# Attention phase: drain of the last group given its own PSUM banks, and the residual-norm, transpose and gating steps reordered on TensorE, ScalarE and VectorE for steps without a main pair

A Trainium2 kernel in raw Bass, reviewed for correctness before it was run.

## The reference

~~~python
import numpy as np
import jax
import jax.numpy as jnp
def _softmax(x, axis=-1):
    return jax.nn.softmax(x, axis=axis)
def _gelu(x):
    return jax.nn.gelu(x, approximate=True)
def _silu(x):
    return jax.nn.silu(x)
def _sigmoid(x):
    return jax.nn.sigmoid(x)
def _layernorm(x, axis=-1, eps=1e-05):
    m = jnp.mean(x, axis=axis, keepdims=True)
    v = jnp.var(x, axis=axis, keepdims=True)
    return (x - m) / jnp.sqrt(v + eps)
def _scatter_add(tgt, idx, src, axis=0):
    return tgt.at[idx].add(src)
def _segment_sum(src, seg, n):
    return jax.ops.segment_sum(src, seg, n)
kernel_name = 'mk_seq_postln_d1_jaxref_r8_5776bb'
def setup_inputs(seed: int=0):
    np.random.seed(seed)
    _w = jnp.asarray
    def _L0_attn_setup():
        import jax, jax.numpy as jnp
        import numpy as np
        EMBED_DIM = 128
        VALUE_DIM = 256
        NUM_HEADS = 8
        KEY_DIM = EMBED_DIM // NUM_HEADS
        HEAD_DIM = VALUE_DIM // NUM_HEADS
        EPS = 1e-05
        B, S = (2, 256)
        def _xavier(k, shape, gain):
            a = gain * np.sqrt(6.0 / (shape[0] + shape[1]))
            return jax.random.uniform(k, shape, jnp.float32, -a, a)
        def _rel_pos(slen):
            lin = jnp.linspace(0.0, 1.0, KEY_DIM // 2)
            angle = jnp.repeat(1.0 / 10000.0 ** lin, 2)
            decay = jnp.log1p(-2.0 ** (-5.0 - jnp.arange(NUM_HEADS, dtype=jnp.float32)))
            idx = jnp.arange(slen, dtype=jnp.float32)
            sin = jnp.sin(idx[:, None] * angle[None, :])
            cos = jnp.cos(idx[:, None] * angle[None, :])
            diff = idx[:, None] - idx[None, :]
            m = jnp.where(diff[None] >= 0, jnp.exp(diff[None] * decay[:, None, None]), 0.0)
            m = m / jnp.sqrt(m.sum(-1, keepdims=True))
            return (sin, cos, m)
        def _rotate_every_two(x):
            x1 = x[..., ::2]
            x2 = x[..., 1::2]
            return jnp.stack((-x2, x1), axis=-1).reshape(x.shape)
        key = jax.random.key(seed)
        ks = jax.random.split(key, 6)
        g = 2.0 ** (-2.5)
        return {'x': jax.random.normal(ks[0], (B, S, EMBED_DIM), jnp.float32), 'wq': _xavier(ks[1], (EMBED_DIM, EMBED_DIM), g), 'wk': _xavier(ks[2], (EMBED_DIM, EMBED_DIM), g), 'wv': _xavier(ks[3], (EMBED_DIM, VALUE_DIM), g), 'wg': _xavier(ks[4], (EMBED_DIM, VALUE_DIM), g), 'wo': _xavier(ks[5], (VALUE_DIM, EMBED_DIM), 1.0)}
    _L0_attn_in = _L0_attn_setup()
    def _L0_ffn_setup():
        import jax, jax.numpy as jnp
        import numpy as np
        E = 8
        H = 128
        F = 128
        K = 2
        B, T = (2, 128)
        key = jax.random.key(seed)
        k1, k2, k3, k4 = jax.random.split(key, 4)
        return {'hidden_states': jax.random.normal(k1, (B, T, H), dtype=jnp.float32), 'router_weight': jax.random.normal(k2, (E, H), dtype=jnp.float32), 'gate_up_proj': jax.random.normal(k3, (E, 2 * F, H), dtype=jnp.float32), 'down_proj': jax.random.normal(k4, (E, H, F), dtype=jnp.float32)}
    _L0_ffn_in = _L0_ffn_setup()
    _d = {'L0_attn_x': _L0_attn_in['x'], 'L0_attn_wq': _L0_attn_in['wq'], 'L0_attn_wk': _L0_attn_in['wk'], 'L0_attn_wv': _L0_attn_in['wv'], 'L0_attn_wg': _L0_attn_in['wg'], 'L0_attn_wo': _L0_attn_in['wo'], 'L0_ffn_router_weight': _L0_ffn_in['router_weight'], 'L0_ffn_gate_up_proj': _L0_ffn_in['gate_up_proj'], 'L0_ffn_down_proj': _L0_ffn_in['down_proj']}
    _x0 = _d['L0_attn_x']
    _d['L0_attn_x'] = jax.random.normal(jax.random.fold_in(jax.random.key(seed), 1), (8, 1024, 128), dtype=_x0.dtype)
    del _x0
    return _d
def reference(L0_attn_x, L0_attn_wq, L0_attn_wk, L0_attn_wv, L0_attn_wg, L0_attn_wo, L0_ffn_router_weight, L0_ffn_gate_up_proj, L0_ffn_down_proj):
    def _L0_attn_ref(x, wq, wk, wv, wg, wo):
        import jax, jax.numpy as jnp
        import numpy as np
        EMBED_DIM = 128
        VALUE_DIM = 256
        NUM_HEADS = 8
        KEY_DIM = EMBED_DIM // NUM_HEADS
        HEAD_DIM = VALUE_DIM // NUM_HEADS
        EPS = 1e-05
        B, S = (2, 256)
        def _xavier(k, shape, gain):
            a = gain * np.sqrt(6.0 / (shape[0] + shape[1]))
            return jax.random.uniform(k, shape, jnp.float32, -a, a)
        def _rel_pos(slen):
            lin = jnp.linspace(0.0, 1.0, KEY_DIM // 2)
            angle = jnp.repeat(1.0 / 10000.0 ** lin, 2)
            decay = jnp.log1p(-2.0 ** (-5.0 - jnp.arange(NUM_HEADS, dtype=jnp.float32)))
            idx = jnp.arange(slen, dtype=jnp.float32)
            sin = jnp.sin(idx[:, None] * angle[None, :])
            cos = jnp.cos(idx[:, None] * angle[None, :])
            diff = idx[:, None] - idx[None, :]
            m = jnp.where(diff[None] >= 0, jnp.exp(diff[None] * decay[:, None, None]), 0.0)
            m = m / jnp.sqrt(m.sum(-1, keepdims=True))
            return (sin, cos, m)
        def _rotate_every_two(x):
            x1 = x[..., ::2]
            x2 = x[..., 1::2]
            return jnp.stack((-x2, x1), axis=-1).reshape(x.shape)
        b, s, _ = x.shape
        sin, cos, mask = _rel_pos(s)
        q = x @ wq
        k = x @ wk * KEY_DIM ** (-0.5)
        v = x @ wv
        g = x @ wg
        q = q.reshape(b, s, NUM_HEADS, KEY_DIM).transpose(0, 2, 1, 3)
        k = k.reshape(b, s, NUM_HEADS, KEY_DIM).transpose(0, 2, 1, 3)
        qr = q * cos + _rotate_every_two(q) * sin
        kr = k * cos + _rotate_every_two(k) * sin
        vr = v.reshape(b, s, NUM_HEADS, HEAD_DIM).transpose(0, 2, 1, 3)
        qk = jnp.einsum('bhik,bhjk->bhij', qr, kr) * mask[None]
        denom = jnp.clip(jnp.abs(jax.lax.stop_gradient(qk).sum(-1, keepdims=True)), 1.0, None)
        qk = qk / denom
        out = jnp.einsum('bhij,bhjd->bihd', qk, vr)
        out = out * jax.lax.rsqrt(jnp.mean(out * out, axis=-1, keepdims=True) + EPS)
        out = out.reshape(b, s, VALUE_DIM)
        out = jax.nn.silu(g) * out
        return out @ wo
    def _L0_ffn_ref(hidden_states, router_weight, gate_up_proj, down_proj):
        import jax, jax.numpy as jnp
        import numpy as np
        E = 8
        H = 128
        F = 128
        K = 2
        B, T = (2, 128)
        b, t, h_dim = hidden_states.shape
        h = hidden_states.reshape(-1, h_dim)
        logits = h @ router_weight.T
        probs = jax.nn.softmax(logits, axis=-1)
        top_v, top_i = jax.lax.top_k(probs, K)
        top_v = top_v / top_v.sum(axis=-1, keepdims=True)
        combine = (jax.nn.one_hot(top_i, E, dtype=top_v.dtype) * top_v[..., None]).sum(axis=1)
        combine = combine.T
        def body(acc, xs):
            gu, dp, w = xs
            gate, up = jnp.split(h @ gu.T, 2, axis=-1)
            out = jax.nn.silu(gate) * up @ dp.T
            return (acc + w[:, None] * out, None)
        acc0 = jnp.zeros_like(h)
        final, _ = jax.lax.scan(body, acc0, (gate_up_proj, down_proj, combine))
        return final.reshape(b, t, h_dim)
    x = L0_attn_x
    x = _layernorm(x + _L0_attn_ref(x, L0_attn_wq, L0_attn_wk, L0_attn_wv, L0_attn_wg, L0_attn_wo), axis=-1)
    x = _layernorm(x + _L0_ffn_ref(x, L0_ffn_router_weight, L0_ffn_gate_up_proj, L0_ffn_down_proj), axis=-1)
    return x
_drawn_inputs = setup_inputs
def setup_inputs(seed=0):
    import zlib
    import numpy as np
    out = dict(_drawn_inputs(seed))
    spreads = {}
    factors = {}
    for name, (base, spread) in spreads.items():
        noise = np.random.default_rng([zlib.crc32(name.encode()), seed]).standard_normal(out[name].shape)
        drawn = base * np.exp(spread * noise) if base else spread * noise
        out[name] = jnp.asarray(drawn.astype(out[name].dtype))
    for name, factor in factors.items():
        out[name] = (out[name] * factor).astype(out[name].dtype)
    return out
~~~

## The kernel before

This version passed the check below.

Parts that the change does not touch are left out, as marked.

~~~python
from contextlib import ExitStack
import numpy as np
import concourse.bass as bass
from concourse import mybir
F32 = mybir.dt.float32
F32R = mybir.dt.float32r
BF16 = mybir.dt.bfloat16
I32 = mybir.dt.int32
ALU = mybir.AluOpType
ACT = mybir.ActivationFunctionType
AX_X = mybir.AxisListType.X
ds = bass.ds
B, S, D = 8, 1024, 128
H, KD, HD = 8, 16, 32
V = H * HD
HA = HD + 1
E, F = 8, 128
P = 128
POS = S // P
PAIRS = POS // 2
NPAIR = B * PAIRS
GROUPS = NPAIR // 2
GT = 4 * P
NCH = B * POS
EPS = 1e-5
RSQRT_MAGIC = float(0x5F3759DF)
NEWTON_LINKS = 2 + 3 * 3 + 1
LN_STATS, LN_COMBINE = 4, 6
C_ID, C_TRI, C_DECAY = 0, 128, 256
C_GAMMA = C_DECAY + H * HA
C_EVEN, C_ODD = C_GAMMA + 1, C_GAMMA + 2
C_GUARD = C_ODD + 1
C_IDX = C_GUARD + POS * H
C_END = C_IDX + E
# ... lines 35 to 69 left out
class Chain:
    def __init__(self, eng, sem, base):
        self.eng, self.sem, self.base, self.n = eng, sem, base, 0
    def step(self, ins):
        self.n += 1
        ins.then_inc(self.sem, 1)
    def wait(self):
        wait(self.eng, self.sem, self.base + self.n)
    def __call__(self, ins):
        self.step(ins)
        self.wait()
def newton_rsqrt(v, n, x, y, t, scale):
    if n == 0:
        return v.tensor_scalar(t.bitcast(I32), x.bitcast(I32), 1, None, ALU.logical_shift_right)
# ... lines 84 to 105 left out
ROUTE_BEST, ROUTE_SECOND, ROUTE_WEIGHTS = 6, 6, 6
ROUTE_LINKS = ROUTE_BEST + ROUTE_SECOND + ROUTE_WEIGHTS
ROUTED_EARLY = GROUPS - 2
def route(dve, link, part, lg, idx, t, exp_done=None):
    n = lg.shape[-1] // E
    def table(x):
# ... lines 112 to 134 left out
def setup(nc, sb, sem, args, T):
# ... lines 136 to 144 left out
    with nc.Block() as block:
        @block.sync
        def _(sp):
            sp.dma_start(T["consts"][:], args["consts"]).then_inc(ld, 16)
            sp.dma_start(T["wall"][:], args["wall"]).then_inc(loads[0], 16)
            sp.dma_start(T["rw"][:], args["rw"]).then_inc(loads[1], 16)
            sp.dma_start(T["wo"][:], args["wo"]).then_inc(loads[2], 16)
            sp.dma_start(T["rotary"][:], args["rotary"]).then_inc(loads[3], 16)
            sp.wait_ge(ld, 16)
# ... lines 154 to 156 left out
        def _(act):
            act.wait_ge(loads[0], 16)
            act.activation(T["wall_hi"][:], T["wall"][:], ACT.Copy).then_inc(part, 1)
            act.wait_ge(loads[3], 16)
            for n, name in enumerate(("cos", "sin")):
                act.activation(rotary_of(name, 0), rotary(n), ACT.Copy).then_inc(queries_done, 1)
            act.wait_ge(queries_done, 2)
        @block.gpsimd
        def _(pool):
            for n in range(PAIRS):
                pool.memset(T["v32"][n][:, :, :, HD:HA], 1.0).then_inc(ones, 1)
                pool.memset(T["v_hi"][n][:, :, :, HD:HA], 1.0).then_inc(ones, 1)
                pool.memset(T["v_lo"][n][:, :, :, HD:HA], 0.0).then_inc(ones, 1)
            pool.memset(T["minus_half"][:], -0.5).then_inc(ones, 1)
            pool.wait_ge(ones, 3 * PAIRS + 1)
        @block.vector
        def _(dve):
# ... lines 174 to 179 left out
            dve.tensor_tensor(T["rw_lo"][:, 0:E], T["rw"][:], T["rw_hi"][:, 0:E].bitcast(F32),
                              ALU.subtract).then_inc(done, 1)
            dve.wait_ge(part, 1)
            dve.tensor_tensor(T["wall_lo"][:], T["wall"][:], T["wall_hi"][:].bitcast(F32),
                              ALU.subtract).then_inc(done, 1)
            dve.wait_ge(loads[3], 16)
            kscale = T["rotary"][:, 2 * POS * KD:].rearrange("p (o h i) -> p o h i", o=1, i=1
                                                             ).broadcast_to([P, POS, H, KD])
            for n, name in enumerate(("cos", "sin")):
                dve.tensor_tensor(rotary_of(name, 1), rotary(n), kscale, ALU.mult).then_inc(tables_done, 1)
            dve.wait_ge(tables_done, 2)
            dve.wait_ge(done, 5)
def attention(nc, st, sb, ps, sem, args, T):
# ... lines 193 to 251 left out
    RMS_SUM = 3
    RMS_LINKS = RMS_SUM + NEWTON_LINKS
    LN_LINKS = 1 + LN_STATS + LN_COMBINE
    def steps(eng, body, between=None):
# ... lines 256 to 258 left out
            body(1, pp)
        with eng.Fori(2, B - 1) as b:
            for pp in range(PAIRS):
                body(b, pp)
        for pp in range(PAIRS):
            body(B - 1, pp)
        for pp in range(PAIRS + 1):
            body(B, pp)
            if between:
                between(pp)
    def tail(b, pp):
        g = 2 * b + pp // 2
        if pp % 2 == 0:
            return g - 1, g - 2, g - 3
        return g - 1, g - 2
    def kv_before(b, pp):
        return (POS - 1) * b + min(2 * max(pp, 0), POS - 1)
    with nc.Block() as block:
        @block.sync
        def _(sp):
            def body(b, pp):
                n = PAIRS * b + pp
                if within(n + 3, NPAIR):
                    j = (pp + 1) % 2
                    wait(sp, xhi_done, n + 2)
                    wait(sp, xlo_done, n + 2)
                    sp.dma_start(xT[j][:], args["xT"][:, ds((n + 3) * 2 * P, 2 * P)]).then_inc(xT_loaded[j], 16)
                if within(n, NPAIR) and pp % 2 == 1:
                    g = 2 * b + pp // 2
                    wait(sp, ln_chain, LN_LINKS * (g - 2) + 1)
                    sp.dma_start(x_tok[pp // 2 % 2][:],
                                 args["x"][ds(g * GT, GT), :].rearrange("(c p) d -> p c d", p=P)
                                 ).then_inc(x_tok_loaded[pp // 2 % 2], 16)
            steps(sp, body)
        @block.tensor
        def _(pe):
# ... lines 295 to 299 left out
                x = slice(c * P, (c + 1) * P)
                three_pass(ps_vg[:], xT_hi[i][:, x], xT_lo[i][:, x], T["wall_hi"][:, 2 * D:],
                           T["wall_lo"][:, 2 * D:]).then_inc(vg_proj, 1)
            def tail_part(b, pp, part):
                if pp % 2 == 0:
                    g = tail(b, pp)[2]
                    if part == 0 and within(g, GROUPS):
                        pe.wait_ge(lgT_read, g + 1)
                        for c in range(4):
                            mm = pe.transpose(ps_t[:, c * P:(c + 1) * P], lgT[:, c * P:(c + 1) * P], ident)
                        mm.then_inc(lg_done, 1)
                    return
                g = tail(b, pp)[0]
                if not within(g, GROUPS):
                    return
                if part == 0:
                    pe.wait_ge(gated_done, g + 1)
                    wait(pe, h1hi_done, g)
                    wait(pe, h1lo_done, g)
                else:
                    pe.wait_ge(gT_read, 2 * g + 1)
                for k in range(4):
                    mm = pe.transpose(ps_t[:, k * P:(k + 1) * P],
                                      gated[:, 2 * part + k // 2, (k % 2) * P:(k % 2 + 1) * P], ident)
                mm.then_inc(gT_done, 1)
            def project_out(b, pp):
                g = tail(b, pp)[1]
                if within(g, GROUPS):
                    pe.wait_ge(gT_read, 2 * g + 2)
                    for c in range(4):
                        for k in range(2):
                            mm = pe.matmul(ps_t[:, c * P:(c + 1) * P], gT[:, c, k, :], T["wo"][:, k * D:(k + 1) * D],
                                           start=(k == 0), stop=(k == 1))
                    mm.then_inc(wo_done, 1)
            def body(b, pp):
                n = PAIRS * b + pp
                i, j = pp % 2, (pp + 1) % 2
                main, front = within(n, NPAIR), within(n + 1, NPAIR)
                ahead = within(n + 2, NPAIR)
                def update(c):
                    pos = 2 * pp + c
                    if pos < POS - 1:
                        wait(pe, kv_read, (POS - 1) * b + pos)
                        pe.matmul(ps_vg[:, 0:H * HA], qk_tok[i][:, c, D:2 * D],
                                  v32[pp % PAIRS][:, c, :, :].rearrange("p h a -> p (h a)"),
                                  start=True, stop=True).then_inc(kv_done, 1)
                def values(c):
# ... lines 347 to 349 left out
                    for h in range(H):
                        if c == 0 and h % 2 == 0:
                            pe.wait_ge(shi_done, 4 * n + h // 2 + 1)
                            pe.wait_ge(slo_done, 4 * n + h // 2 + 1)
                        cols = slice((2 * c + h % 2) * P, (2 * c + h % 2 + 1) * P)
                        o = ps_o[:, h * HA:(h + 1) * HA]
                        for k, (s, v) in enumerate(((s_hi, v_hi), (s_hi, v_lo), (s_lo, v_hi))):
                            mm = pe.matmul(o, s[i][h // 2][:, cols], v[pp % PAIRS][:, c, h, :], start=(h == 0 and k == 0),
                                           stop=(pos == 0), skip_group_check=True)
                    if pos:
                        if pos == 1:
                            pe.wait_ge(kv_read, (POS - 1) * b + 1)
                        else:
                            pe.wait_ge(state_done, (POS - 2) * b + pos - 1)
                        mm = pe.matmul(ps_o[:, 0:H * HA], q32[pp % PAIRS][:, c, :], state[pos % 2][:],
                                       start=False, stop=True, skip_group_check=True)
                    mm.then_inc(o_done, 1)
                def first_vg():
                    if ahead:
                        wait(pe, v_done, 6 * (n + 2))
                        wait(pe, kv_read, kv_before(b, pp + 1))
                        project_vg(n + 2, i, 0)
                def second_vg():
                    if ahead:
                        pe.wait_ge(v_done, 6 * (n + 2) + 3)
                        project_vg(n + 2, i, 1)
                def scores(g):
                    wait(pe, s32_done, 4 * n + g + 1)
                    rows = slice(32 * g, 32 * g + 32)
                    for c in range(2):
                        mm = three_pass(ps_s[g][:, c * 2 * P:(c + 1) * 2 * P], k_hi[j][rows, c, :],
                                        k_lo[j][rows, c, :], q_hi[j][rows, c, :, :], q_lo[j][rows, c, :, :])
                    mm.then_inc(scores_done, 1)
                if front and main:
                    pe.wait_ge(v_done, 6 * (n + 2))
# ... lines 385 to 389 left out
                if ahead:
                    pe.wait_ge(xhi_done, n + 3)
                    pe.wait_ge(xlo_done, n + 3)
                    for c in range(2):
                        x = slice(c * P, (c + 1) * P)
                        mm = three_pass(ps_qk[:, c * 2 * D:(c + 1) * 2 * D], xT_hi[i][:, x], xT_lo[i][:, x],
                                        T["wall_hi"][:, 0:2 * D], T["wall_lo"][:, 0:2 * D])
                    mm.then_inc(qk_proj, 1)
                if main:
                    update(1)
                if pp % 2 == 0:
                    project_out(b, pp)
                if front:
                    scores(0)
                    scores(1)
                first_vg()
                if pp % 2 == 1:
                    g = tail(b, pp)[1]
                    if within(g, GROUPS):
                        pe.wait_ge(h1_done, 4 * (g + 1))
                        wait(pe, lg_read, g)
                        for c in range(4):
                            mm = pe.transpose(ps_t[:, c * P:(c + 1) * P], resid[:, c, :], ident)
                        mm.then_inc(h1T_done, 1)
                if front:
                    scores(2)
                    scores(3)
                if ahead:
                    pe.wait_ge(qktok_done, n + 3)
                    for k in range(4):
                        mm = pe.transpose(ps_qk[:, k * P:(k + 1) * P],
                                          qk_tok[i][:, k % 2, (k // 2) * D:(k // 2 + 1) * D], ident)
                    mm.then_inc(qkT_done, 1)
                if pp % 2 == 0:
                    _, summed, routed = tail(b, pp)
                    if within(routed, GROUPS):
                        pe.wait_ge(h1hi_done, routed + 1)
                        pe.wait_ge(h1lo_done, routed + 1)
                        if within(summed, GROUPS):
                            pe.wait_ge(ln_chain, LN_LINKS * summed + 1)
                        at = ds(routed * GT, GT)
                        three_pass(ps_t[:], T["rw_hi"][:], T["rw_lo"][:], T["h1T_hi"][:, at],
                                   T["h1T_lo"][:, at]).then_inc(lgT_done, 1)
                if main:
                    values(0)
                second_vg()
                if pp % 2 == 1:
                    tail_part(b, pp, 0)
                if main:
                    values(1)
                tail_part(b, pp, pp % 2)
            steps(pe, body)
        @block.scalar
        def _(act):
            def read_vg(b, pp, c):
                n, i, own = PAIRS * b + pp, pp % 2, pp % PAIRS
                act.wait_ge(vg_proj, 2 * n + c + 1)
                if c == 0:
                    wait(act, o_done, 2 * (n - 3))
                    wait(act, vlo_done, 2 * (n - 3))
                v = ps_vg[:, 0:V].rearrange("p (h d) -> p h d", d=HD)
                act.activation(v32[own][:, c, :, 0:HD], v, ACT.Copy).then_inc(v_done, 1)
                act.activation(v_hi[own][:, c, :, 0:HD], v, ACT.Copy).then_inc(v_done, 1)
                if c == 0:
                    wait(act, go_done, n - 3)
                act.activation(gate[pp // 2 % 2][:, 2 * i + c, :], ps_vg[:, V:2 * V], ACT.Silu
                               ).then_inc(v_done, 1)
            def tail_part(b, pp, part):
                g = tail(b, pp)[2 if pp % 2 == 0 else 0]
                if not within(g, GROUPS):
                    return
                if pp % 2 == 1:
                    if part == 0:
                        wait(act, wo_done, g)
                    act.wait_ge(gT_done, 2 * g + part + 1)
                    act.activation(gT[:, 2 * part:2 * part + 2, :, :],
                                   ps_t[:].rearrange("p (c k i) -> p c k i", c=2, k=2), ACT.Copy
                                   ).then_inc(gT_read, 1)
                else:
                    act.wait_ge(lg_done, g + 1)
                    act.activation(T["logits"][:, ds(g * 4 * E, 4 * E)].rearrange("p (c e) -> p c e", e=E),
                                   ps_t[:].rearrange("p (c e) -> p c e", e=P)[:, :, 0:E], ACT.Copy).then_inc(lg_read, 1)
            def body(b, pp):
                n = PAIRS * b + pp
                i, j = pp % 2, (pp + 1) % 2
                main, front = within(n, NPAIR), within(n + 1, NPAIR)
                q = ps_qk[:, 0:2 * P].rearrange("p (c i) -> p c i", c=2)
                k = ps_qk[:, 2 * P:].rearrange("p (c i) -> p c i", c=2)
                def upper_scores(g):
                    if front:
                        wait(act, o_done, 2 * n)
                        act.wait_ge(s32_done, 4 * (n + 1) + g + 1)
                        act.activation(s_hi[j][g][:], s32[g][:], ACT.Copy).then_inc(shi_done, 1)
                def upper_qk():
                    if within(n + 2, NPAIR):
                        act.wait_ge(qkT_done, n + 3)
                        for par in range(2):
                            act.activation(q_hi[i][:, :, par, :], q, ACT.Copy, scale=par_mask[par]
                                           ).then_inc(qkhi_done, 1)
                        act.activation(k_hi[i][:], k, ACT.Copy).then_inc(qkhi_done, 1)
                        act.activation(q32[(pp + 2) % PAIRS][:], q, ACT.Copy).then_inc(qkhi_done, 1)
                def read_o(c):
                    if not main:
                        return
                    m = 2 * n + c
                    act.wait_ge(o_done, m + 1)
                    o = ps_o[:, 0:H * HA].rearrange("p (h a) -> p h a", a=HA)
                    act.activation(o_sb[pp // 2 % 2][:, 2 * i + c, :, :], o, ACT.Copy).then_inc(osb_done, 1)
                    wait(act, ms_done, m - 1)
                    act.activation(o_sq[c][:], o[:, :, 0:HD], ACT.Square).then_inc(osb_done, 1)
                g = tail(b, pp)[2 if pp % 2 == 0 else 1]
                if pp % 2 == 1 and within(g, GROUPS):
                    act.wait_ge(ln_r_done, 2 * (g + 1))
                    for c in range(4):
                        act.activation(resid[:, c, :], resid[:, c, :], ACT.Identity, scale=ln_r[:, c:c + 1],
                                       bias=ln_shift[:, c:c + 1]).then_inc(h1_done, 1)
                if within(n + 3, NPAIR):
                    act.wait_ge(xT_loaded[j], 16 * (2 * b + (pp + 3) // 2 + 1))
                    wait(act, vg_proj, 2 * (n + 2))
                    wait(act, xlo_done, n + 2)
                    act.activation(xT_hi[j][:], xT[j][:], ACT.Copy).then_inc(xhi_done, 1)
                if within(n + 2, NPAIR):
                    read_vg(b, pp + 2, 0)
                upper_scores(0)
                if pp % 2 == 1 and within(g, GROUPS):
                    act.wait_ge(h1T_done, g + 1)
                    act.activation(T["h1T_hi"][:, ds(g * GT, GT)], ps_t[:], ACT.Copy).then_inc(h1hi_done, 1)
                upper_scores(1)
                upper_scores(2)
                upper_qk()
                if main and pp % 2 == 0:
                    wait(act, gated_done, 2 * b + pp // 2 - 1)
                read_o(0)
                upper_scores(3)
                if pp % 2 == 1:
                    tail_part(b, pp, 0)
                if pp % 2 == 0 and within(g, GROUPS):
                    act.wait_ge(lgT_done, g + 1)
                    wait(act, lg_done, g)
                    act.activation(lgT[:], ps_t[:], ACT.Copy).then_inc(lgT_read, 1)
                if within(n + 2, NPAIR):
                    read_vg(b, pp + 2, 1)
                read_o(1)
                tail_part(b, pp, pp % 2)
            def exp_early(pp):
                if pp == 2:
                    act.wait_ge(T["routing_chain"], ROUTE_BEST + ROUTE_SECOND)
                    act.activation(early["ratio"], early["gap"], ACT.Exp).then_inc(T["exp_done"], 1)
            steps(act, body, exp_early)
        @block.gpsimd
        def _(pool):
            def v_lower(n, j, c):
                j = j % PAIRS
                pool.wait_ge(v_done, 6 * (n + 1) + 3 * c + 2)
                pool.tensor_tensor(v_lo[j][:, c, :, 0:HD], v32[j][:, c, :, 0:HD], v_hi[j][:, c, :, 0:HD],
                                   ALU.subtract).then_inc(vlo_done, 1)
            def body(b, pp):
                n = PAIRS * b + pp
                i, j = pp % 2, (pp + 1) % 2
                main, front = within(n, NPAIR), within(n + 1, NPAIR)
                def lower_scores(g):
                    if front:
                        wait(pool, o_done, 2 * n)
                        pool.wait_ge(shi_done, 4 * (n + 1) + g + 1)
                        pool.tensor_tensor(s_lo[j][g][:], s32[g][:], s_hi[j][g][:], ALU.subtract).then_inc(slo_done, 1)
                if front:
                    v_lower(n, pp + 1, 0)
                    v_lower(n, pp + 1, 1)
                if within(n - 1, NPAIR):
# ... lines 559 to 562 left out
                    pool.tensor_tensor(o, gate[(pp - 1) // 2 % 2][:, 2 * j:2 * j + 2, :].rearrange(by_head, d=HD), o,
                                       ALU.mult).then_inc(go_done, 1)
                if within(n + 2, NPAIR):
                    pool.wait_ge(rope_done, 2 * (n + 3))
# ... lines 567 to 577 left out
                if pp % 2 == 0:
                    summed = tail(b, pp)[1]
                    if within(summed, GROUPS):
                        pool.wait_ge(ln_chain, LN_LINKS * (summed + 1))
                        wait(pool, h1_done, 4 * summed)
                        pool.tensor_tensor(ln_r[:], ln_v[:], T["minus_half"][:], ALU.pow).then_inc(ln_r_done, 1)
                        pool.wait_ge(ln_r_done, 2 * summed + 1)
                        pool.tensor_tensor(ln_shift[:], ln_mv[:, :, 0], ln_r[:], ALU.mult).then_inc(ln_r_done, 1)
            steps(pool, body)
        @block.vector
        def _(dve):
# ... lines 589 to 592 left out
            def body(b, pp):
# ... lines 594 to 600 left out
                def rms_link():
# ... lines 602 to 617 left out
                    else:
                        if rms.n == RMS_SUM + 1:
                            wait(dve, gated_done, rooted)
                        rms.step(newton_rsqrt(dve, rms.n - RMS_SUM, rms_v[:], rms_r[:], rms_t[:], float(HD) ** 0.5))
                rows = [resid[:, c, :] for c in range(4)]
# ... lines 623 to 632 left out
                def state_update(c):
                    pos, m = 2 * pp + c, 2 * n + c
                    rms_link()
                    if 0 < pos < POS - 1:
                        dve.wait_ge(kv_read, (POS - 1) * b + pos + 1)
                        wait(dve, o_done, m)
                        dve.scalar_tensor_tensor(out=state[(pos + 1) % 2][:], in0=state[pos % 2][:],
                                                 scalar=con[:, C_GAMMA:C_GAMMA + 1], in1=kv_masked[c][:],
                                                 op0=ALU.mult, op1=ALU.add).then_inc(state_done, 1)
                def causal(g):
                    if front:
# ... lines 644 to 648 left out
                        dve.tensor_tensor(s32[g][:].rearrange("p (r i) -> p r i", i=P),
                                          ps_s[g][:].rearrange("p (r i) -> p r i", i=P), tri, ALU.mult
                                          ).then_inc(s32_done, 1)
                if main:
                    product_read(0)
                if within(n + 2, NPAIR):
# ... lines 655 to 657 left out
                    two = "p (d t) -> p d t"
                    dve.tensor_tensor(rot_a[:], ps_qk[:], T["cos"][:, at], ALU.mult).then_inc(rope_done, 1)
                if main:
                    product_read(1)
                if within(n + 2, NPAIR):
                    rms_link()
                    dve.tensor_tensor(rot_b[:].rearrange(two, t=2), ps_qk[:].rearrange(two, t=2)[:, :, ::-1],
                                      T["sin"][:, at].rearrange(two, t=2), ALU.mult).then_inc(rope_done, 1)
                if within(n - 1, NPAIR):
                    square_sum(b, pp - 1, 1)
                if main:
                    state_update(0)
                causal(0)
                causal(1)
                while not front and within(rooted, GROUPS) and rms.n < RMS_LINKS:
                    rms_link()
                if within(summed, GROUPS):
                    ln = Chain(dve, ln_chain, LN_LINKS * summed)
                    ln.wait()
                    wait(dve, h1T_done, summed)
                    dve.wait_ge(wo_done, summed + 1)
                    dve.wait_ge(x_tok_loaded[pp // 2 % 2], 16 * (b + pp // 2 // 2))
                    ln.step(dve.tensor_tensor(resid[:].rearrange("p c d -> p (c d)"), ps_t[:],
                                              x_tok[pp // 2 % 2][:].rearrange("p c d -> p (c d)"), ALU.add))
                causal(2)
                causal(3)
                if within(applied, GROUPS):
                    dve.wait_ge(h1hi_done, applied + 1)
                    at = ds(applied * GT, GT)
                    dve.tensor_tensor(T["h1T_lo"][:, at], ps_t[:], T["h1T_hi"][:, at].bitcast(F32), ALU.subtract
                                      ).then_inc(h1lo_done, 1)
                if within(gating, GROUPS):
                    dve.wait_ge(rms_chain, RMS_LINKS * (gating + 1))
                    dve.wait_ge(go_done, 2 * (gating + 1))
                    wait(dve, gT_done, 2 * gating)
                    r = rms_r[:].rearrange("p (h o) -> p h o", o=1).broadcast_to([P, 4 * H, HD])
                    dve.tensor_tensor(gated[:].rearrange("p c (h d) -> p (c h) d", d=HD),
                                      o_sb[(pp // 2 - 1) % 2][:, :, :, 0:HD].rearrange("p c h d -> p (c h) d"), r,
                                      ALU.mult).then_inc(gated_done, 1)
                rms_link()
                if within(n + 2, NPAIR):
                    dve.wait_ge(qkhi_done, 4 * (n + 3))
                    q = ps_qk[:, 0:2 * P].rearrange("p (c i) -> p c i", c=2)
                    k = ps_qk[:, 2 * P:].rearrange("p (c i) -> p c i", c=2)
                    for par in range(2):
                        dve.scalar_tensor_tensor(out=q_lo[i][:, :, par, :], in0=q, scalar=par_mask[par],
                                                 in1=q_hi[i][:, :, par, :].bitcast(F32), op0=ALU.mult,
                                                 op1=ALU.subtract).then_inc(qklo_done, 1)
                        rms_link()
                    dve.tensor_tensor(k_lo[i][:], k, k_hi[i][:].bitcast(F32), ALU.subtract).then_inc(qklo_done, 1)
                rms_link()
                if within(summed, GROUPS):
                    ln = Chain(dve, ln_chain, LN_LINKS * summed + 1)
                    ln.wait()
                    layernorm_stats(dve, ln, rows, ln_st)
                rms_link()
                if within(summed, GROUPS):
                    wait(dve, ln_r_done, 2 * summed)
                    layernorm_combine(dve, Chain(dve, ln_chain, LN_LINKS * summed + 1 + LN_STATS), ln_st, ln_mv,
                                      ln_v, ln_t, sign=-1.0)
# ... lines 718 to 722 left out
            def route_early(pp):
                if pp == 1:
                    dve.wait_ge(lg_read, ROUTED_EARLY)
                    dve.wait_ge(rope_done, 2 * NPAIR)
                for part in {1: (0, 1), 2: (2,)}.get(pp, ()):
                    link = Chain(dve, T["routing_chain"], (0, ROUTE_BEST, ROUTE_BEST + ROUTE_SECOND)[part])
                    route(dve, link, part, T["logits"][:, 0:ROUTED_EARLY * 4 * E], idx, early, (T["exp_done"], 1))
            steps(dve, body, route_early)
LATE = (GROUPS - ROUTED_EARLY) * 4
THIRD = E * F
def routing(nc, sb, ps, sem, args, T):
# ... lines 734 to 750 left out
    with nc.Block() as block:
# ... lines 752 to 758 left out
        def _(dve):
            def split(first, last, count):
# ... lines 761 to 763 left out
                dve.wait_ge(hi_part, count)
                dve.tensor_tensor(lo, w, hi.bitcast(F32), ALU.subtract).then_inc(parts_done, 1)
            split(0, NCH - LATE, 1)
            for part in range(3):
# ... lines 768 to 770 left out
            for g in range(1, GROUPS, 2):
                dve.wait_ge(tr_done, g + 1)
                dve.tensor_copy(T["wT"][:, g * GT:(g + 1) * GT], banks[g % 8][:]).then_inc(read_odd, 1)
            dve.wait_ge(read_odd, GROUPS // 2)
        @block.scalar
        def _(act):
            def upper(n):
                part = slice(n * THIRD, (n + 1) * THIRD)
                act.wait_ge(loaded[n], 16)
                act.activation(T["experts_hi"][:, part], experts[:, part], ACT.Copy).then_inc(ehi, 1)
            def read(groups):
                for g in groups:
                    act.wait_ge(tr_done, g + 1)
                    act.activation(T["wT"][:, g * GT:(g + 1) * GT], banks[g % 8][:], ACT.Copy).then_inc(read_even, 1)
            act.wait_ge(sel_loaded, 16)
            act.activation(T["sel"][:], sel_staging[:], ACT.Copy).then_inc(sel_done, 1)
            read((0,))
            upper(0)
# ... lines 789 to 798 left out
        def _(pool):
            pool.wait_ge(ehi, 1)
            pool.tensor_tensor(T["experts_lo"][:, 0:THIRD], experts[:, 0:THIRD],
                               T["experts_hi"][:, 0:THIRD].bitcast(F32), ALU.subtract).then_inc(elo, 1)
            pool.wait_ge(elo, 1)
        @block.tensor
        def _(pe):
            pe.wait_ge(parts_done, 1)
            for g in range(GROUPS):
                if g == ROUTED_EARLY:
                    pe.wait_ge(parts_done, 2)
                wait(pe, read_odd if g % 2 else read_even, (g - 8) // 2 + 1)
                for c in range(4):
                    mm = pe.transpose(banks[g % 8][:, c * P:(c + 1) * P], parts[:, 4 * g + c, :].bitcast(F32),
                                      con[:, C_ID:C_ID + P])
                mm.then_inc(tr_done, 1)
def experts(nc, sb, ps, sem, args, T):
    con = T["consts"]
# ... lines 817 to 838 left out
    LN_LINKS = LN_STATS + LN_COMBINE
    ROUND = 2 * E
    TURNS = GROUPS // 2
    STEPS = GROUPS * E
# ... lines 843 to 852 left out
    with nc.Block() as block:
        @block.tensor
        def _(pe):
# ... lines 856 to 859 left out
            def body(t, k):
# ... lines 861 to 896 left out
                if k % E == 2 and within(done, GROUPS):
                    pe.wait_ge(z_done, done + 1)
                    bank = ps_acc[(k // E - 1) % 2]
                    for c in range(4):
                        mm = pe.transpose(bank[:, c * P:(c + 1) * P], z[:, c * P:(c + 1) * P], ident)
                    mm.then_inc(zT_done, 1)
            steps(pe, body, 2)
        @block.scalar
        def _(act):
            def body(t, k):
                n = ROUND * t + k
                if within(n + 1, STEPS):
# ... lines 909 to 913 left out
                    wait(act, uw_done, n)
                    act.activation(w_sb[i][:], ps_w[i][:], ACT.Copy).then_inc(wsb_done, 1)
                if within(n, STEPS):
                    i = k % 2
                    act.wait_ge(a_done, n + 1)
                    wait(act, down_mm, n - 1)
                    act.activation(a_hi[i][:], a32[i][:], ACT.Copy).then_inc(ahi_done, 1)
                done = 2 * t + k // E - 1
                if k % E == 3 and within(done, GROUPS):
                    act.wait_ge(zT_done, done + 1)
                    wait(act, y_done, 4 * done)
                    act.activation(z_tok[:], ps_acc[(k // E - 1) % 2][:], ACT.Copy).then_inc(ztok_done, 1)
            steps(act, body, 1)
        @block.gpsimd
        def _(pool):
            def body(t, k):
# ... lines 930 to 938 left out
                if k % E == 6 and within(done, GROUPS):
                    pool.wait_ge(ln_chain, LN_LINKS * (done + 1))
                    wait(pool, y_done, 4 * done)
                    pool.tensor_tensor(ln_r[:], ln_v[:], T["minus_half"][:], ALU.pow).then_inc(ln_r_done, 1)
                if k % E == 4 and within(group, GROUPS):
                    at = ds(group * GT, GT)
# ... lines 945 to 954 left out
        def _(dve):
            def body(t, k):
                n = ROUND * t + k
                if within(n, STEPS):
# ... lines 959 to 961 left out
                    wait(dve, a_done, n)
                    dve.tensor_tensor(uw[:], w_sb[i][:], ps_up[i][:], ALU.mult).then_inc(uw_done, 1)
                    dve.wait_ge(uw_done, n + 1)
                    dve.wait_ge(silu_done, n + 1)
                    wait(dve, alo_done, n - 1)
                    dve.tensor_tensor(a32[i][:], act_s[i][:], uw[:], ALU.mult).then_inc(a_done, 1)
                done, i = 2 * t + k // E - 1, (k // E - 1) % 2
                if k % E == 1 and within(done, GROUPS):
# ... lines 970 to 983 left out
                if k % E == 7 and within(done, GROUPS):
                    dve.wait_ge(ln_chain, LN_LINKS * (done + 1))
                    dve.wait_ge(ln_r_done, done + 1)
                    wait(dve, stored[i], 16 * (t + (k // E - 1) // 2))
                    for c in range(4):
                        dve.tensor_scalar(y[i][:, c, :], z_tok[:, c * P:(c + 1) * P], ln_mv[:, c, 0:1],
                                          ln_r[:, c:c + 1], ALU.subtract, ALU.mult).then_inc(y_done, 1)
            steps(dve, body, 0)
        @block.sync
# ... lines 993 to 1002 left out
def build(nc, args):
    T = {}
    with ExitStack() as keep:
        def pool_of(stack):
            def sb(name, shape, dt):
                return stack.enter_context(nc.sbuf_tensor(name, shape, dt))
            def ps(name, shape):
                return stack.enter_context(nc.psum_tensor(name, shape, F32))
            return sb, ps
        def sem(name):
            return keep.enter_context(nc.semaphore(name))
# ... lines 1014 to 1044 left out
def kernel(**inputs):
# ... lines 1046 to 1061 left out
    args = {n: nc.dram_tensor(f"in_{n}", v.shape, mybir.dt.from_np(v.dtype), kind="ExternalInput").ap()
            for n, v in arrays.items()}
    args["out"] = nc.dram_tensor("out_y", (B * S, D), F32, kind="ExternalOutput").ap()
# ... lines 1065 to 1068 left out
~~~

## The change

The change shortens the serial drain after the last pair of the attention phase. The last group's gated transposes and output projection move from the shared bank `ps_t` to the idle score banks `ps_s[0..2]`, so they need not queue behind the previous group's use of `ps_t`. In steps without a main pair, TensorE, ScalarE and VectorE serve the newest group's gating and transposes before the older group's normalised residual. Steps with a main pair keep their old order.

~~~diff
--- before.py
+++ after.py
@@ -270,8 +270,10 @@
         g = 2 * b + pp // 2
         if pp % 2 == 0:
             return g - 1, g - 2, g - 3
         return g - 1, g - 2
+    def bank_for(g, stage):
+        return ps_s[stage] if isinstance(g, int) and g == GROUPS - 1 else ps_t
     def kv_before(b, pp):
         return (POS - 1) * b + min(2 * max(pp, 0), POS - 1)
     with nc.Block() as block:
         @block.sync
@@ -311,25 +313,28 @@
                     return
                 g = tail(b, pp)[0]
                 if not within(g, GROUPS):
                     return
-                if part == 0:
-                    pe.wait_ge(gated_done, g + 1)
+                bank = bank_for(g, part)
+                pe.wait_ge(gated_done, g + 1)
+                if bank is ps_s[part]:
+                    pe.wait_ge(s32_done, 4 * NPAIR)
+                elif part == 0:
                     wait(pe, h1hi_done, g)
                     wait(pe, h1lo_done, g)
                 else:
                     pe.wait_ge(gT_read, 2 * g + 1)
                 for k in range(4):
-                    mm = pe.transpose(ps_t[:, k * P:(k + 1) * P],
+                    mm = pe.transpose(bank[:, k * P:(k + 1) * P],
                                       gated[:, 2 * part + k // 2, (k % 2) * P:(k % 2 + 1) * P], ident)
                 mm.then_inc(gT_done, 1)
             def project_out(b, pp):
                 g = tail(b, pp)[1]
                 if within(g, GROUPS):
                     pe.wait_ge(gT_read, 2 * g + 2)
                     for c in range(4):
                         for k in range(2):
-                            mm = pe.matmul(ps_t[:, c * P:(c + 1) * P], gT[:, c, k, :], T["wo"][:, k * D:(k + 1) * D],
+                            mm = pe.matmul(bank_for(g, 2)[:, c * P:(c + 1) * P], gT[:, c, k, :], T["wo"][:, k * D:(k + 1) * D],
                                            start=(k == 0), stop=(k == 1))
                     mm.then_inc(wo_done, 1)
             def body(b, pp):
                 n = PAIRS * b + pp
@@ -363,8 +368,16 @@
                             pe.wait_ge(state_done, (POS - 2) * b + pos - 1)
                         mm = pe.matmul(ps_o[:, 0:H * HA], q32[pp % PAIRS][:, c, :], state[pos % 2][:],
                                        start=False, stop=True, skip_group_check=True)
                     mm.then_inc(o_done, 1)
+                def transpose_h1():
+                    g = tail(b, pp)[1]
+                    if within(g, GROUPS):
+                        pe.wait_ge(h1_done, 4 * (g + 1))
+                        wait(pe, lg_read, g)
+                        for c in range(4):
+                            mm = pe.transpose(ps_t[:, c * P:(c + 1) * P], resid[:, c, :], ident)
+                        mm.then_inc(h1T_done, 1)
                 def first_vg():
                     if ahead:
                         wait(pe, v_done, 6 * (n + 2))
                         wait(pe, kv_read, kv_before(b, pp + 1))
@@ -402,16 +415,10 @@
                 if front:
                     scores(0)
                     scores(1)
                 first_vg()
-                if pp % 2 == 1:
-                    g = tail(b, pp)[1]
-                    if within(g, GROUPS):
-                        pe.wait_ge(h1_done, 4 * (g + 1))
-                        wait(pe, lg_read, g)
-                        for c in range(4):
-                            mm = pe.transpose(ps_t[:, c * P:(c + 1) * P], resid[:, c, :], ident)
-                        mm.then_inc(h1T_done, 1)
+                if main and pp % 2 == 1:
+                    transpose_h1()
                 if front:
                     scores(2)
                     scores(3)
                 if ahead:
@@ -437,8 +444,10 @@
                     tail_part(b, pp, 0)
                 if main:
                     values(1)
                 tail_part(b, pp, pp % 2)
+                if not main and pp % 2 == 1:
+                    transpose_h1()
             steps(pe, body)
         @block.scalar
         def _(act):
             def read_vg(b, pp, c):
@@ -462,9 +471,9 @@
                     if part == 0:
                         wait(act, wo_done, g)
                     act.wait_ge(gT_done, 2 * g + part + 1)
                     act.activation(gT[:, 2 * part:2 * part + 2, :, :],
-                                   ps_t[:].rearrange("p (c k i) -> p c k i", c=2, k=2), ACT.Copy
+                                   bank_for(g, part)[:].rearrange("p (c k i) -> p c k i", c=2, k=2), ACT.Copy
                                    ).then_inc(gT_read, 1)
                 else:
                     act.wait_ge(lg_done, g + 1)
                     act.activation(T["logits"][:, ds(g * 4 * E, 4 * E)].rearrange("p (c e) -> p c e", e=E),
@@ -497,26 +506,32 @@
                     act.activation(o_sb[pp // 2 % 2][:, 2 * i + c, :, :], o, ACT.Copy).then_inc(osb_done, 1)
                     wait(act, ms_done, m - 1)
                     act.activation(o_sq[c][:], o[:, :, 0:HD], ACT.Square).then_inc(osb_done, 1)
                 g = tail(b, pp)[2 if pp % 2 == 0 else 1]
-                if pp % 2 == 1 and within(g, GROUPS):
-                    act.wait_ge(ln_r_done, 2 * (g + 1))
-                    for c in range(4):
-                        act.activation(resid[:, c, :], resid[:, c, :], ACT.Identity, scale=ln_r[:, c:c + 1],
-                                       bias=ln_shift[:, c:c + 1]).then_inc(h1_done, 1)
+                def shift_and_scale():
+                    if pp % 2 == 1 and within(g, GROUPS):
+                        act.wait_ge(ln_r_done, 2 * (g + 1))
+                        for c in range(4):
+                            act.activation(resid[:, c, :], resid[:, c, :], ACT.Identity, scale=ln_r[:, c:c + 1],
+                                           bias=ln_shift[:, c:c + 1]).then_inc(h1_done, 1)
+                if main:
+                    shift_and_scale()
                 if within(n + 3, NPAIR):
                     act.wait_ge(xT_loaded[j], 16 * (2 * b + (pp + 3) // 2 + 1))
                     wait(act, vg_proj, 2 * (n + 2))
                     wait(act, xlo_done, n + 2)
                     act.activation(xT_hi[j][:], xT[j][:], ACT.Copy).then_inc(xhi_done, 1)
                 if within(n + 2, NPAIR):
                     read_vg(b, pp + 2, 0)
                 upper_scores(0)
-                if pp % 2 == 1 and within(g, GROUPS):
-                    act.wait_ge(h1T_done, g + 1)
-                    act.activation(T["h1T_hi"][:, ds(g * GT, GT)], ps_t[:], ACT.Copy).then_inc(h1hi_done, 1)
-                upper_scores(1)
-                upper_scores(2)
+                def upper_h1():
+                    if pp % 2 == 1 and within(g, GROUPS):
+                        act.wait_ge(h1T_done, g + 1)
+                        act.activation(T["h1T_hi"][:, ds(g * GT, GT)], ps_t[:], ACT.Copy).then_inc(h1hi_done, 1)
+                    upper_scores(1)
+                    upper_scores(2)
+                if main:
+                    upper_h1()
                 upper_qk()
                 if main and pp % 2 == 0:
                     wait(act, gated_done, 2 * b + pp // 2 - 1)
                 read_o(0)
@@ -530,8 +545,11 @@
                 if within(n + 2, NPAIR):
                     read_vg(b, pp + 2, 1)
                 read_o(1)
                 tail_part(b, pp, pp % 2)
+                if not main:
+                    shift_and_scale()
+                    upper_h1()
             def exp_early(pp):
                 if pp == 2:
                     act.wait_ge(T["routing_chain"], ROUTE_BEST + ROUTE_SECOND)
                     act.activation(early["ratio"], early["gap"], ACT.Exp).then_inc(T["exp_done"], 1)
@@ -676,25 +694,32 @@
                     ln.wait()
                     wait(dve, h1T_done, summed)
                     dve.wait_ge(wo_done, summed + 1)
                     dve.wait_ge(x_tok_loaded[pp // 2 % 2], 16 * (b + pp // 2 // 2))
-                    ln.step(dve.tensor_tensor(resid[:].rearrange("p c d -> p (c d)"), ps_t[:],
+                    ln.step(dve.tensor_tensor(resid[:].rearrange("p c d -> p (c d)"), bank_for(summed, 2)[:],
                                               x_tok[pp // 2 % 2][:].rearrange("p c d -> p (c d)"), ALU.add))
                 causal(2)
                 causal(3)
-                if within(applied, GROUPS):
-                    dve.wait_ge(h1hi_done, applied + 1)
-                    at = ds(applied * GT, GT)
-                    dve.tensor_tensor(T["h1T_lo"][:, at], ps_t[:], T["h1T_hi"][:, at].bitcast(F32), ALU.subtract
-                                      ).then_inc(h1lo_done, 1)
-                if within(gating, GROUPS):
-                    dve.wait_ge(rms_chain, RMS_LINKS * (gating + 1))
-                    dve.wait_ge(go_done, 2 * (gating + 1))
-                    wait(dve, gT_done, 2 * gating)
-                    r = rms_r[:].rearrange("p (h o) -> p h o", o=1).broadcast_to([P, 4 * H, HD])
-                    dve.tensor_tensor(gated[:].rearrange("p c (h d) -> p (c h) d", d=HD),
-                                      o_sb[(pp // 2 - 1) % 2][:, :, :, 0:HD].rearrange("p c h d -> p (c h) d"), r,
-                                      ALU.mult).then_inc(gated_done, 1)
+                def lower_h1():
+                    if within(applied, GROUPS):
+                        dve.wait_ge(h1hi_done, applied + 1)
+                        at = ds(applied * GT, GT)
+                        dve.tensor_tensor(T["h1T_lo"][:, at], ps_t[:], T["h1T_hi"][:, at].bitcast(F32), ALU.subtract
+                                          ).then_inc(h1lo_done, 1)
+                def gate_output():
+                    if within(gating, GROUPS):
+                        dve.wait_ge(rms_chain, RMS_LINKS * (gating + 1))
+                        dve.wait_ge(go_done, 2 * (gating + 1))
+                        wait(dve, gT_done, 2 * gating)
+                        r = rms_r[:].rearrange("p (h o) -> p h o", o=1).broadcast_to([P, 4 * H, HD])
+                        dve.tensor_tensor(gated[:].rearrange("p c (h d) -> p (c h) d", d=HD),
+                                          o_sb[(pp // 2 - 1) % 2][:, :, :, 0:HD].rearrange("p c h d -> p (c h) d"), r,
+                                          ALU.mult).then_inc(gated_done, 1)
+                if main:
+                    lower_h1()
+                gate_output()
+                if not main:
+                    lower_h1()
                 rms_link()
                 if within(n + 2, NPAIR):
                     dve.wait_ge(qkhi_done, 4 * (n + 3))
                     q = ps_qk[:, 0:2 * P].rearrange("p (c i) -> p c i", c=2)
~~~

## The check

The check is the build for the chip, then a run in the instruction-level simulator with its race detector on. The run must end, and the outputs must be finite and agree with the reference within bounds. The ways it can end:

A. it passes
B. a data race: two accesses to the same memory (SBUF, PSUM or DRAM) that nothing orders, a PSUM bank conflict among them
C. a semaphore race: a wait that different increments can meet, or an increment or clear that is not ordered with a wait and can change what the wait sees
D. deadlock or hang: instructions wait on each other for ever, whether the build finds the cycle, the simulator stops, or the run times out
E. NaN or inf turns up in an output or on the way
F. wrong values: finite, but they differ from the reference by more than the check allows
G. a read of memory that was never written or still holds another tile's data, or an access out of bounds
H. the build refuses the kernel: no space, an operand or instruction that the hardware rules do not allow, or a check of the builder such as low-precision accumulation
I. the chip stops the program with an error

## The review, before the run

Sizes: NPAIR = 32 and GROUPS = 16. The drain is `body(8, 0..4)`, that is n = 32..36.

**Banks in the drain (safe).** `bank_for` leaves `ps_t` only for the Python integer g = 15. That value arises at (8,1) for the gated transposes and at (8,2) for the projection and `summed`.
- PE, ACT and DVE all call the same function, so writers and readers agree on the bank.
- The last readers of `ps_s` are the `causal` products. `pe.wait_ge(s32_done, 4 * NPAIR)` waits for all 128 of them, and the projection into `ps_s[2]` follows on the same queue.
- ACT's reads wait for `gT_done` 31 and 32, and DVE's read waits for `wo_done` 16.
- Each `ps_s` tile spans 512 fp32 columns, the same as `ps_t`.

**Drain order (no cycle found).**
- (8,1): DVE gates group 15, giving `gated_done` 16. PE transposes both halves and ACT copies both, giving `gT_read` 32.
- ACT then scales group 14 (`ln_r_done` 30, `h1_done` 60). PE transposes it (`h1T_done` 15), ACT writes `h1T_hi`, and DVE's moved `lower_h1` sees `h1hi_done` 15.
- (8,2): `project_out` needs `gT_read` 32. The residual add needs `h1T_done` 15 and `wo_done` 16. The router matmul needs `ln_chain` at LN_LINKS*15+1. All are supplied earlier.
- (8,3) and (8,4) finish group 15 with matching counts. `route_early` and `exp_early` still find their counts.

**`not main` is also true in the prologue.** The lines of `steps` that start it are left out. Even so, `front` work for pair 0 must run at n = -1, and `max(pp, 0)` in `kv_before` shows that negative pp occurs. At (0,-1), main is false and front is true. PE's moved `transpose_h1` and DVE's `lower_h1` are empty there, because the group is negative.

**ACT's `upper_h1` is not empty there, and it deserves the least trust.** It wraps more than the h1 copy. `upper_scores(1)` and `upper_scores(2)` sit inside it, outside its `if`. At n = -1 the old order was 0, 1, 2, 3. The new order is `upper_scores(0)`, `upper_qk`, `upper_scores(3)`, `read_vg(b, pp + 2, 1)`, then `upper_scores(1)` and `upper_scores(2)`.

`shi_done` is one counter whose value stands for the index g:

| shi_done | tile just written |
|---|---|
| 1 | s_hi[0][0] |
| 2 | s_hi[0][3] |
| 3 | s_hi[0][1] |
| 4 | s_hi[0][2] |

Pool's `pool.wait_ge(shi_done, 4 * (n + 1) + g + 1)` for g = 1 waits for 2. It then reads `s_hi[j][1]` with j = 0, which ACT has not written. For g = 2 it waits for 3 and reads `s_hi[0][2]`, also unwritten.

Nothing else visible orders the two. `wait(pool, o_done, 2 * n)` has a negative target. The visible waits of the step concern `v_done` and `rope_done`. The Pool lines left out could save this by waiting for `shi_done` 4 first.

The window is wide. Between counts 2 and 3, ACT runs three `read_vg` activations and a 512-column copy. The Trainium skill's architecture overview says engines synchronise only through semaphores, so ACT's program order does not help Pool.

PE's `values(0)` for pair 0 uses the same g-to-count mapping on `shi_done` and `slo_done`. `s32[1]` may also be overwritten early if DVE's left-out guard relies on `slo_done`.

**Deadlock in the prologue.** ACT's late copies wait only for `s32_done` 2 and 3. In `second_vg`, the wait ahead of `vg_proj` 4 is only `v_done` 9, which `read_vg(b, pp + 2, 0)` supplies. No cycle arises.

**How it shows.** ACT's write of `s_hi[0][1]` and Pool's read of it are unordered, which is a data race. If that tile was never written before, Pool reads NaN first, so an uninitialised or non-finite report is the main alternative.

Shapes, dtypes and numerics are otherwise unchanged.

A 4%, B 68%, C 2%, D 4%, E 9%, F 2%, G 10%, H 1%, I 0%

Forecast: B

## The result

The version read memory that it had not written, or went out of bounds.

~~~text
RuntimeError: Attempt to read data for sbuf tensor s_hi0_1 (id: 64) accessed memory that's uninitialized
~~~

## The repair

A later version passed the same check. Against the failing version:

~~~diff
--- before.py
+++ after.py
@@ -521,22 +521,22 @@
                     wait(act, xlo_done, n + 2)
                     act.activation(xT_hi[j][:], xT[j][:], ACT.Copy).then_inc(xhi_done, 1)
                 if within(n + 2, NPAIR):
                     read_vg(b, pp + 2, 0)
                 upper_scores(0)
                 def upper_h1():
                     if pp % 2 == 1 and within(g, GROUPS):
                         act.wait_ge(h1T_done, g + 1)
                         act.activation(T["h1T_hi"][:, ds(g * GT, GT)], ps_t[:], ACT.Copy).then_inc(h1hi_done, 1)
-                    upper_scores(1)
-                    upper_scores(2)
                 if main:
                     upper_h1()
+                upper_scores(1)
+                upper_scores(2)
                 upper_qk()
                 if main and pp % 2 == 0:
                     wait(act, gated_done, 2 * b + pp // 2 - 1)
                 read_o(0)
                 upper_scores(3)
                 if pp % 2 == 1:
                     tail_part(b, pp, 0)
                 if pp % 2 == 0 and within(g, GROUPS):
                     act.wait_ge(lgT_done, g + 1)
~~~

## Why

**The fault.** The change wraps four things of ScalarE's step in `def upper_h1():`. They are the guarded h1 copy (its wait and its activation) and the two calls `upper_scores(1)` and `upper_scores(2)`, which stand outside the function's `if`. A step with a main pair still calls it after `upper_scores(0)`. A step without one calls it at the end, through `if not main:`.

`not main` holds in the drain and also in the prologue. In the drain n is at least 32, so `front` is false and the two score calls do nothing. At n = -1, `within(n + 1, NPAIR)` asks about pair 0 and is true, while `main` is false. The score copies of pair 0 are therefore real work in a step whose order has changed. With pp odd, j is 0.

**From the order to the message.** ScalarE's new order at n = -1 is:
1. `upper_scores(0)` writes `s_hi[0][0]`, and `shi_done` becomes 1.
2. `upper_qk()` runs.
3. `upper_scores(3)` writes `s_hi[0][3]`, and `shi_done` becomes 2.
4. `read_vg(b, pp + 2, 1)` runs.
5. `upper_scores(1)` and `upper_scores(2)` raise the count to 3 and 4.

Pool waits with `pool.wait_ge(shi_done, 4 * (n + 1) + g + 1)`. For g = 1 the target is 2, which tile 3 has met. Pool then subtracts `s_hi[j][g][:]`, that is `s_hi[0][1]`. The wait `wait(pool, o_done, 2 * n)` has a negative target and holds nothing back.

`front` is false at n = -2, and no line shown writes these tiles anywhere else. The tile is thus unwritten, and the message names `s_hi0_1`.

The message names no engine. TensorE also reads this tile, in `values(0)` for pair 0. It first waits for `slo_done` to reach 2, which in the code shown only Pool's subtractions raise. If Pool's left-out calls run in ascending order, Pool reads first.

**The repair.** It takes `upper_scores(1)` and `upper_scores(2)` out of `upper_h1` and puts them, unconditionally, after `if main: upper_h1()`.
- At n = -1 the copies again run in the order 0, 1, 2, 3, so each value of `shi_done` stands for the tile its waiter reads. The later version passed the same check.
- This is a cure. It restores the order that Pool's and TensorE's counts encode, and adds no memset to hide the read.
- In steps with a main pair the order is the same before and after.

The late h1 copy in the drain stays, as do `bank_for`, the moved `transpose_h1`, `shift_and_scale`, and the `lower_h1`/`gate_output` order. The repair leaves them alone and the check passes, so they do not by themselves cause this failure.

**Not settled.** The run stopped at this read. Whether the race detector would also have reported ScalarE's later write against Pool's read is not shown. Tile 2 had the same defect, with target 3 met by tile 1; no run shows a failure there.

## On a chip

Probably harmful, not run: Pool's read is not ordered after ScalarE's write, and the Trainium skill's "Trainium Architecture — The Big Picture" says that engines run in parallel and synchronise only through semaphores. If Pool got there first, it would subtract whatever bytes the tile held, and `s_lo` would be wrong for heads 2 and 3 of pair 0, or for heads 4 and 5 with tile 2, with nothing shown that would report it. This rests on the code and that page.

## The review in hindsight

The review named the cause exactly: the two score calls inside `upper_h1`, the step n = -1, the wait target 2 met by tile 3, and the tile `s_hi[0][1]`. It chose B, and the result is G.

The step that went wrong is "If that tile was never written before, Pool reads NaN first, so an uninitialised or non-finite report is the main alternative." The condition was left open although the code shown points one way. `front` is `within(n + 1, NPAIR)`, so n = -1 is the first step in which `upper_scores` can write anything, and no other line shown writes `s_hi`. Pair 0 is thus the first use of these tiles.

The review also worked out that "The window is wide", with three activations and a 512-column copy between counts 2 and 3. A wide window makes it likely that the read comes before the write in the run. An early read of a tile on its first use meets unwritten memory, and the simulator stops there. The same early read of a reused tile would have found old data and left the race as the likelier report.

## What to carry to other kernels

When a block of steps moves under a condition such as `not main`, list every trip in which the condition holds, the prologue as well as the drain, and check each call in the block for work in those trips. When one semaphore counts several tiles and the waiters take the count as a tile index, the producer's order is part of the contract. Write out the counts tile by tile after any reordering. If the tile is on its first use and the read comes before the write in the run, expect an uninitialised read to be reported before a race.
